# A change to a kernel

A Trainium2 kernel in raw Bass. Each change is traced through the code before it is run; then its result is given, and at the end why.

## The inputs

From the reference program:

~~~python
kernel_name = 'mk_decoder_preln_d2_seqx_r8_4a52e8'
~~~

The reference program's inputs, by name, type and shape:

~~~text
x: float32 [8, 256, 128]
ctx_1024: float32 [8, 256, 128]
L0_attn_ln_w: float32 [128]
L0_attn_ln_b: float32 [128]
L0_attn_W_in: float32 [128, 512]
L0_attn_conv_w: float32 [256, 1, 4]
L0_attn_conv_b: float32 [256]
L0_attn_W_xproj: float32 [256, 136]
L0_attn_W_dt: float32 [8, 256]
L0_attn_b_dt: float32 [256]
L0_attn_A_log: float32 [256, 64]
L0_attn_D: float32 [256]
L0_attn_W_out: float32 [256, 128]
L0_xattn_Wq: float32 [128, 1024]
L0_xattn_Wk: float32 [128, 1024]
L0_xattn_Wv: float32 [128, 1024]
L0_xattn_Wk_ip: float32 [128, 1024]
L0_xattn_Wv_ip: float32 [128, 1024]
L0_xattn_Wk_ap: float32 [128, 1024]
L0_xattn_Wv_ap: float32 [128, 1024]
L0_xattn_Wo: float32 [1024, 128]
L0_xattn_bo: float32 [128]
L0_xattn_rel_k: float32 [33, 64]
L0_xattn_rel_v: float32 [33, 64]
L0_xattn_alpha: float32 []
L0_xattn_beta: float32 []
L0_ffn_shared_up: float32 [512, 128]
L0_ffn_shared_gate: float32 [512, 128]
L0_ffn_shared_down: float32 [128, 512]
L0_ffn_routed_up: float32 [7, 512, 128]
L0_ffn_routed_gate: float32 [7, 512, 128]
L0_ffn_routed_down: float32 [7, 128, 512]
L0_ffn_router_w: float32 [7, 128]
L1_attn_Wq: float32 [128, 128]
L1_attn_bq: float32 [128]
L1_attn_Wk: float32 [128, 128]
L1_attn_bk: float32 [128]
L1_attn_Wv: float32 [128, 128]
L1_attn_bv: float32 [128]
L1_attn_temperature: float32 [16, 1, 1]
L1_xattn_wq: float32 [128, 128]
L1_xattn_wk: float32 [128, 128]
L1_xattn_wv: float32 [128, 128]
L1_xattn_wo: float32 [128, 128]
L1_ffn_w_fc: float32 [512, 128]
L1_ffn_b_fc: float32 [512]
L1_ffn_w_proj: float32 [128, 512]
L1_ffn_b_proj: float32 [128]
~~~

## The kernel

This version passes the check below. Parts that the changes do not touch are left out, as marked.

~~~python
import numpy as np
from contextlib import ExitStack
import concourse.bass as bass
import concourse.mybir as mybir
F32 = mybir.dt.float32
BF16 = mybir.dt.bfloat16
ALU = mybir.AluOpType
ACT = mybir.ActivationFunctionType
AX_X = mybir.AxisListType.X
P = 128
B, L, D = 8, 256, 128
TILES = B * 2
TOK = B * L
BANK = 512
EPS = 1e-5
class Chain:
    def __init__(self, engine, sem):
        self.engine, self.sem, self.count = engine, sem, 0
    def link(self, instruction):
        self.count += 1
        instruction.then_inc(self.sem, 1)
        self.engine.wait_ge(self.sem, self.count)
def stage_semaphores(nc, ctx, prefix):
    taken = []
    def sem(name):
        taken.append(nc.alloc_semaphore(name=prefix + name))
        return taken[-1]
# ... lines 28 to 51 left out
        ins = nc.scalar.activation(norm.squares[:, t, :], x[:, t, :], ACT.Square, bias=norm.neg_mean[:, t:t + 1],
                                   accum_out=norm.var[:, t:t + 1])
# ... lines 54 to 70 left out
        ins = nc.vector.tensor_scalar(xn[:, t, :], x[:, t, :], norm.neg_mean[:, t:t + 1], norm.rs[:, t:t + 1],
                                      ALU.add, ALU.mult)
        if t % 4 == 3:
            ins.then_inc(norm.xn_ready, 1)
def after(engine, sem, count):
    if not isinstance(count, int) or count > 0:
        engine.wait_ge(sem, count)
# ... lines 78 to 97 stand in the diff
        w_out = sb("w_out", [P, CT, D])
        ln_wb = sb("ln_wb", [P, 2])
        cols_in = sb("cols_in", [P, CT, TAPS + 3])
        conv_w, conv_b = cols_in[:, :, 0:TAPS], cols_in[:, :, TAPS:TAPS + 1]
        dt_b, skip_d = cols_in[:, :, TAPS + 1], cols_in[:, :, TAPS + 2]
        a_neg = sb("a_neg", [P, CT, NS])
        rs2 = sb("rs2", [P, TILES])
        normed = sb("normed", [P, TILES, D])
        u = sb("u", [P, CT, TOK])
# ... lines 107 to 118 stand in the diff
        squares = work[3][:, 0:TOK].rearrange("p (n d) -> p n d", d=D)
# ... lines 120 to 173 stand in the diff
            nc.gpsimd.memset(norm.mhalf[:], -0.5).then_inc(norm.rs_step, 1)
            for q in range(4):
                r = slice(4 * q, 4 * q + 4)
# ... lines 177 to 180 left out
                chain.link(nc.gpsimd.tensor_tensor(rs2[:, r], norm.rs[:, r], norm.rs[:, r], ALU.mult))
                chain.link(nc.gpsimd.tensor_tensor(rs2[:, r], rs2[:, r], norm.var[:, r], ALU.mult))
                chain.link(nc.gpsimd.tensor_scalar(rs2[:, r], rs2[:, r], 1.0, EPS, ALU.mult, ALU.add))
# ... lines 184 to 192 stand in the diff
                chain.link(nc.gpsimd.tensor_scalar(delta[:, k, cols], delta[:, k, cols], 1.0, 1.0, ALU.mult, ALU.add))
                nc.gpsimd.tensor_tensor(gate[:, k, cols], gate[:, k, cols], delta[:, k, cols], ALU.mult)\
# ... lines 195 to 217 stand in the diff
            act.wait_ge(loaded, 16 * len(LOADS))
            nc.scalar.activation(a_neg[:], a_neg[:], ACT.Exp).then_inc(a_exp, 1)
            act.wait_ge(pad_zeroed, 2)
            act.wait_ge(norm.squared, 4)
            def turned_copy(q):
                act.wait_ge(turned, q + 1)
                nc.scalar.activation(
                    xn_t[:, q * BANK:(q + 1) * BANK].rearrange("p (b r h) -> p b h r", b=2, h=2),
                    banks[:, q, :].rearrange("p (b h r) -> p b h r", b=2, h=2), ACT.Identity,
                    scale=ln_wb[:, 0:1], bias=ln_wb[:, 1:2]).then_inc(xnt_ready, 1)
            turned_copy(1)
            for h in range(2):
                cols = slice(h * HALF, (h + 1) * HALF)
                for k in range(CT):
                    act.wait_ge(xi_done, h * CT + k + 1)
                    nc.scalar.activation(padded[k][:, 4 * h:4 * h + 4, TAPS - 1:], time(pairs[2 + k]), ACT.Copy)\
# ... lines 234 to 236 left out
                for k in range(CT):
                    act.wait_ge(z_done, h * CT + k + 1)
                    nc.scalar.activation(gate[:, k, cols], pairs[k], ACT.Copy, scale=0.5)
                    nc.scalar.activation(delta[:, k, cols], pairs[k], ACT.Tanh, scale=0.5).then_inc(z_tanh, 1)
# ... lines 241 to 251 stand in the diff
                for k in range(CT):
                    act.wait_ge(v_done, h * CT + k + 1)
                    nc.scalar.activation(work[2 + k][:, cols], pairs[k], ACT.Abs, bias=dt_b[:, k:k + 1])\
                        .then_inc(abs_done, 1)
                    act.wait_ge(gate_ready, h * CT + k + 1)
                    nc.scalar.activation(delta[:, k, cols], pairs[k], ACT.Relu, bias=dt_b[:, k:k + 1])
# ... lines 258 to 285 stand in the diff
            norm_means(nc, dve, norm, x_res[:])
            dve.wait_ge(norm.mean_ready, 4)
# ... lines 288 to 291 left out
            for q in range(4):
# ... lines 293 to 297 left out
                if q % 2 == 1:
                    dve.wait_ge(turned, q)
                    nc.vector.tensor_scalar(
                        xn_t[:, (q - 1) * BANK:q * BANK].rearrange("p (b r h) -> p b h r", b=2, h=2),
                        banks[:, q - 1, :].rearrange("p (b h r) -> p b h r", b=2, h=2),
                        ln_wb[:, 0:1], ln_wb[:, 1:2], ALU.mult, ALU.add).then_inc(xnt_ready, 1)
# ... lines 304 to 307 left out
            for h in range(2):
                cols = slice(h * HALF, (h + 1) * HALF)
                for k in range(CT):
                    dve.wait_ge(xi_copied, h * CT + k + 1)
                    acc, x_pad = time(u[:, k, cols]), padded[k][:, 4 * h:4 * h + 4, :]
                    chain.link(nc.vector.tensor_scalar(acc, x_pad[:, :, 0:L], conv_w[:, k, 0:1],
                                                       conv_b[:, k, :], ALU.mult, ALU.add))
                    for tap in range(1, TAPS):
                        ins = nc.vector.scalar_tensor_tensor(out=acc, in0=x_pad[:, :, tap:tap + L],
                                                             scalar=conv_w[:, k, tap:tap + 1], in1=acc,
# ... lines 318 to 321 left out
                for k in range(CT):
                    dve.wait_ge(tanh_done, h * CT + k + 1)
                    nc.vector.scalar_tensor_tensor(out=u[:, k, cols], in0=du[:, k, cols], scalar=1.0, in1=u[:, k, cols],
                                                   op0=ALU.add, op1=ALU.mult).then_inc(u_ready, 1)
            for t in range(TILES):
                ins = nc.vector.tensor_scalar(normed[:, t, :], x_res[:, t, :], norm.neg_mean[:, t:t + 1],
                                              norm.rs[:, t:t + 1], ALU.add, ALU.mult)
# ... lines 329 to 337 stand in the diff
                    dve.wait_ge(u_ready, h * CT + k + 1)
                    nc.vector.tensor_scalar(du[:, k, cols], work[2 + k][:, cols], 1.0, None, ALU.add).then_inc(one_added, 1)
                    dve.wait_ge(one_added, h * CT + k + 1)
                    nc.vector.scalar_tensor_tensor(out=lost, in0=du[:, k, cols], scalar=-1.0, in1=work[2 + k][:, cols],
                                                   op0=ALU.add, op1=ALU.subtract).then_inc(lost_ready, 1)
                for k in range(CT):
                    log = work[2 + k][:, cols]
                    dve.wait_ge(ln_done, h * CT + k + 1)
                    nc.vector.scalar_tensor_tensor(out=log, in0=du[:, k, cols], scalar=1.0, in1=log,
                                                   op0=ALU.is_gt, op1=ALU.mult).then_inc(log_ready, 1)
                for k in range(CT):
                    dve.wait_ge(log1p_ready, h * CT + k + 1)
                    chain.link(nc.vector.tensor_tensor(delta[:, k, cols], delta[:, k, cols], work[2 + k][:, cols], ALU.add))
# ... lines 351 to 375 stand in the diff
                        .then_inc(y_read, 1)
                dve.wait_ge(y_read, CT * (quarter + 1))
                dve.wait_ge(gate_ready, len(UNITS))
                nc.vector.tensor_tensor(u[:, :, cols], u[:, :, cols], gate[:, :, cols], ALU.mult).then_inc(gated, 1)
            def add_out(quarter):
                r = slice(4 * quarter, 4 * quarter + 4)
                dve.wait_ge(out_done, quarter + 1)
                dve.wait_ge(normed_ready, 1)
                nc.vector.tensor_tensor(normed[:, r, :], normed[:, r, :],
                                        banks[:, y_bank, :].rearrange("p (n d) -> p n d", d=D), ALU.add)\
# ... lines 386 to 399 stand in the diff
        def _(pe):
            pe.wait_ge(loaded, 16 * len(LOADS))
            def turn(half):
                for t in range(8 * half, 8 * half + 8):
                    if t % 4 == 0:
                        pe.wait_ge(norm.xn_ready, t // 4 + 1)
                    ins = nc.tensor.transpose(banks[:, t // 4, (t % 4) * P:(t % 4 + 1) * P], xn[:, t, :], ident[:])
                    if t % 4 == 3:
                        ins.then_inc(turned, 1)
            def project(dst, weights, rhs, h, done):
                for q in range(2):
                    for i, (w, r) in enumerate(zip(weights, rhs)):
                        ins = nc.tensor.matmul(dst[:, q * BANK:(q + 1) * BANK], w,
                                               r[:, h * HALF + q * BANK:h * HALF + (q + 1) * BANK],
                                               start=(i == 0), stop=(i == len(weights) - 1))
                ins.then_inc(done, 1)
            turn(0)
            for h in range(2):
                pe.wait_ge(xnt_ready, 2 * h + 2)
                for k in range(CT):
                    after(pe, xi_copied, (h - 1) * CT + k + 1)
                    project(pairs[2 + k], [w_in[:, k * P:(k + 1) * P]], [xn_t], h, xi_done)
                if h == 0:
                    turn(1)
                    pe.wait_ge(xnt_ready, 4)
                for k in range(CT):
                    after(pe, z_tanh, (h - 1) * CT + k + 1)
                    project(pairs[k], [w_in[:, DI + k * P:DI + (k + 1) * P]], [xn_t], h, z_done)
            us = [u[:, k, :] for k in range(CT)]
            for h in range(2):
                pe.wait_ge(u_ready, (h + 1) * CT)
# ... lines 431 to 457 stand in the diff
                    b, h = t // 2, t % 2
                    for k in range(CT):
                        ins = nc.tensor.matmul(banks[:, y_bank, (t % 4) * P:(t % 4 + 1) * P],
# ... lines 461 to 497 stand in the diff
    TEXT, IMG = 77, 16
    SEG = [(0, TEXT), (TEXT, TEXT + IMG), (TEXT + IMG, L)]
    NEAR = TEXT + MAXREL - 1
# ... lines 501 to 504 left out
    UNITS = 7
    BAND_ROWS = 7
    DEEP = 4
    LAG = 3
    with ExitStack() as ctx:
        def sb(name, shape, dt=F32):
            return ctx.enter_context(nc.sbuf_tensor("c_" + name, shape, dt))
        sem = stage_semaphores(nc, ctx, "c_")
        ident = sb("ident", [P, P])
# ... lines 514 to 536 left out
        y_t = [o_b[:].rearrange("p a n -> p (a n)")[:, c * 4 * NEAR:(c + 1) * 4 * NEAR]
# ... lines 538 to 543 left out
        banks = ctx.enter_context(nc.psum_tensor("c_banks", [P, 8, BANK], F32))
# ... lines 545 to 549 left out
        rel_k0_ready, tr_x, xnt_ready = sem("rel_k0_ready"), sem("tr_x"), sem("xnt_ready")
# ... lines 551 to 557 left out
        rel_staged, scored, max_done, exp_done, z_done, z_ready = (sem(n) for n in (
            "rel_staged", "scored", "max_done", "exp_done", "z_done", "z_ready"))
        normed, turned, t_copied, rel_saved, out_done, o_copied = (sem(n) for n in (
# ... lines 561 to 582 left out
        def _(sp):
            sp.dma_start(w_q, io["c_weights"][:, 0, :]).then_inc(loaded, 16)
            for dst, src in LOADS:
                sp.dma_start(dst[:], io[src]).then_inc(loaded, 16)
            sp.dma_start(weights[:, 1:7, :], io["c_weights"][:, 1:7, :]).then_inc(kv_loaded, 16)
            def load(b, slot, last=False):
                for c in range(2):
                    after(sp, pj_done[c], (b - 1) * UNITS + 1)
                sp.dma_start(ctx_in[:], io["c_ctx"][:, bass.ds(2 * b, 2), :]).then_inc(ctx_loaded, 16)
            batches(sp, load)
            sp.wait_ge(pj_done[0], UNITS * B)
            sp.wait_ge(pj_done[1], UNITS * B)
            sp.dma_start(band, io["c_band"]).then_inc(band_loaded, 16)
        @block.gpsimd
        def _(pool):
# ... lines 598 to 606 left out
            def body(b, slot, last=False):
                for n in range(H):
# ... lines 609 to 616 left out
                    elif n * BAND_ROWS < NEAR:
                        part = band[:, n * BAND_ROWS:min((n + 1) * BAND_ROWS, NEAR), :]
                        pool.wait_ge(band_loaded, 16)
                        nc.gpsimd.tensor_tensor(part, part, rel_v0[0:TEXT].unsqueeze(1).to_broadcast(part.shape),
                                                ALU.subtract).then_inc(band_ready, 1)
# ... lines 622 to 799 left out
        def _(pe):
# ... lines 801 to 814 left out
            def project(b, step):
                units = b * UNITS
                i = (step - 1) % 2
                if step == 0:
                    pe.wait_ge(ctx_loaded, b * 16 + 16)
                if step == 3 and isinstance(b, int) and b == 0:
                    pe.wait_ge(kv_loaded, 16)
                if step == 3:
                    pe.wait_ge(pj_copied[0], units + 1)
                    pe.wait_ge(pj_copied[1], units + 1)
                for c in range(2):
                    after(pe, pj_copied[c], units + step)
                    if isinstance(b, int) and b == 0 and step == 0:
                        pe.wait_ge(near_copied[c], PAIRS)
                    if step == 0:
                        ins = nc.tensor.transpose(pj[c][:, 0:P], ctx_in[:, c, :], ident[:])
                    elif step <= 2:
                        for a in range(2):
                            pair = 4 * i + 2 * c + a
                            ins = nc.tensor.matmul(pj[c][:, a * L:(a + 1) * L], w_q[:, pair * P:(pair + 1) * P],
                                                   xb[:, bass.ds(b, 1), :], start=True, stop=True)
                    elif step <= 4:
                        for a in range(2):
                            pair = 4 * i + 2 * c + a
                            for seg, (k0, k1) in enumerate(SEG):
                                ins = nc.tensor.matmul(pj[c][:, a * L + k0:a * L + k1],
                                                       w_k[:, seg, pair * P:(pair + 1) * P], ctx_t[:, k0:k1],
                                                       start=True, stop=True)
                    elif c == 0:
                        ins = nc.tensor.matmul(pj[0], ctx_t[:, P:L], w_v[:, 2, i * BANK:(i + 1) * BANK],
                                               start=True, stop=True)
                    else:
                        for seg in range(3):
                            ins = nc.tensor.matmul(pj[1], ctx_seg[:, seg, :], w_v[:, seg, i * BANK:(i + 1) * BANK],
                                                   start=(seg == 0), stop=(seg == 2))
                    ins.then_inc(pj_done[c], 1)
# ... lines 851 to 951 left out
def turn_tiles(nc, pe, src, ident, dst, done, ready=None):
# ... lines 953 to 955 left out
        ins = nc.tensor.transpose(dst[:, t // 4, (t % 4) * P:(t % 4 + 1) * P], src[:, t, :], ident)
        if t % 4 == 3:
            ins.then_inc(done, 1)
def experts_stage(nc, io, x_res):
# ... lines 960 to 962 left out
    with ExitStack() as ctx:
        def sb(name, shape, dt=F32):
            return ctx.enter_context(nc.sbuf_tensor("e_" + name, shape, dt))
        sem = stage_semaphores(nc, ctx, "e_")
        ident = sb("ident", [P, P])
# ... lines 968 to 975 left out
        top, total = sb("top", [P, 4, TILES]), sb("total", [P, TILES])
        silu = sb("silu", [P, 2, BANK])
        hidden = sb("hidden", [P, 2, FT, BANK])
        banks = ctx.enter_context(nc.psum_tensor("e_banks", [P, 8, BANK], F32))
        loaded, dve_step = sem("loaded"), sem("dve_step")
        logits_set, turned, xnt_ready, routed = (sem(n) for n in ("logits_set", "turned", "xnt_ready", "routed"))
        shifted, exp_done = sem("shifted"), sem("exp_done")
# ... lines 983 to 1121 left out
def channel_attention_stage(nc, io, x_res):
    H, DH = 16, 8
    with ExitStack() as ctx:
        def sb(name, shape, dt=F32):
            return ctx.enter_context(nc.sbuf_tensor("h_" + name, shape, dt))
        sem = stage_semaphores(nc, ctx, "h_")
        ident = sb("ident", [P, P])
# ... lines 1129 to 1142 left out
        banks = ctx.enter_context(nc.psum_tensor("h_banks", [P, 8, BANK], F32))
        s_bank = [banks[:, i, :].rearrange("p (a n) -> p a n", a=2) for i in range(2)]
        y_bank = [banks[:, 2 + i, 0:L] for i in range(2)]
        loaded, q_zeroed = sem("loaded"), sem("q_zeroed")
        turned, xnt_ready = sem("turned"), sem("xnt_ready")
        q_done, q_ready, kv_done, kv_ready, temp_ready = (sem(n) for n in (
            "q_done", "q_ready", "kv_done", "kv_ready", "temp_ready"))
        staged, scored, max_done, exp_done, z_done, q_scaled, out_done, y_added = (sem(n) for n in (
# ... lines 1151 to 1204 left out
        def _(dve):
# ... lines 1206 to 1218 left out
            def scale(b, slot, m):
# ... lines 1220 to 1246 left out
        def _(pe):
# ... lines 1248 to 1258 left out
            def read_out(b, slot, m):
                pe.wait_ge(q_scaled, b * H + (m + 1))
                if m == 0:
                    after(pe, y_added, b - 1)
                for a in range(2):
                    ins = nc.tensor.matmul(y_bank[slot], q_heads[:, a, m, :], e_b[:, m % 2, a, :],
                                           start=(m == 0 and a == 0), stop=(m == H - 1 and a == 1))
                ins.then_inc(out_done, 1)
# ... lines 1267 to 1280 left out
def correlation_stage(nc, io, x_res):
    H, DH = 16, 8
    LAGS, KEPT = L, int(np.floor(np.log(L)))
    C = B * D
    with ExitStack() as ctx:
        def sb(name, shape, dt=F32):
            return ctx.enter_context(nc.sbuf_tensor("a_" + name, shape, dt))
        sem = stage_semaphores(nc, ctx, "a_")
        ident = sb("ident", [P, P])
# ... lines 1290 to 1310 left out
        soft, total = sb("soft", [P, B, KEPT]), sb("total", [P, B])
# ... lines 1312 to 1316 left out
        banks = ctx.enter_context(nc.psum_tensor("a_banks", [P, 8, BANK], F32))
        loaded, ctx_loaded, cross_ready, dve_step = (sem(n) for n in ("loaded", "ctx_loaded", "cross_ready", "dve_step"))
# ... lines 1319 to 1321 left out
        v_done, v_ready, vo_done, vo_ready = (sem(n) for n in ("v_done", "v_ready", "vo_done", "vo_ready"))
# ... lines 1323 to 1501 left out
def quantized_ffn_stage(nc, io, x_res):
# ... lines 1503 to 1510 left out
    with ExitStack() as ctx:
        def sb(name, shape, dt=F32):
            return ctx.enter_context(nc.sbuf_tensor("f_" + name, shape, dt))
        sem = stage_semaphores(nc, ctx, "f_")
# ... lines 1515 to 1528 left out
        banks = ctx.enter_context(nc.psum_tensor("f_banks", [P, 6, BANK], F32))
        banks_b = ctx.enter_context(nc.psum_tensor("f_banks_b", [P, 2, 2 * BANK], BF16))
        loaded, dve_step = sem("loaded"), sem("dve_step")
# ... lines 1532 to 1539 left out
        def blocks(ap):
# ... lines 1541 to 1557 left out
        def _(act):
# ... lines 1559 to 1564 left out
            for t in range(STEPS + 3):
# ... lines 1566 to 1569 left out
                if t > 2:
# ... lines 1571 to 1573 left out
                    nc.scalar.activation(h_t[:, m % 2, :], banks_b[:, m % 2, :], ACT.Copy).then_inc(ht_ready, 1)
        @block.vector
        def _(dve):
# ... lines 1577 to 1591 left out
            quantize(blocks(w_pr[:]), blocks(w_pr_q[:]), amax_w[:, 1, :]).then_inc(wq_ready, 1)
# ... lines 1593 to 1602 left out
            for t in range(STEPS + 4):
                if t < STEPS:
                    dve.wait_ge(fc_done, t + 1)
                    after(dve, gelu_done, t - 1)
                    nc.vector.tensor_tensor(fc[:, t % 2, :].rearrange("p (a n) -> p a n", a=2),
                                            banks[:, 2 * (t % 2):2 * (t % 2) + 2, :],
                                            b_fc[:].unsqueeze(1).to_broadcast([P, 2, FF]), ALU.add).then_inc(fc_ready, 1)
# ... lines 1610 to 1615 left out
                if 2 <= t <= STEPS + 1:
# ... lines 1617 to 1620 left out
                    nc.vector.tensor_tensor(blocks(h_q[:, m % 2, :]), blocks(act_h[:, m % 3, :]),
                                            bcast(amax_h[:, m % 3, :], BLK), ALU.subtract).then_inc(hq_ready, 1)
# ... lines 1623 to 1630 left out
        def _(pe):
            pe.wait_ge(loaded, 16 * len(LOADS))
            for i in range(2):
                pe.wait_ge(wq_ready, i + 1)
                for f in range(FT):
                    part = w_fc_q[:, f, :] if i == 0 else w_pr_q[:, f * P:(f + 1) * P]
# ... lines 1637 to 1671 left out
def decoder(nc, io, out):
    STAGES = [mamba_stage, cross_attention_stage, experts_stage, channel_attention_stage, correlation_stage,
              quantized_ffn_stage]
    def rows(ap):
        return ap.rearrange("b (p h) d -> p b (h d)", h=2)
    with ExitStack() as ctx:
        x_res = ctx.enter_context(nc.sbuf_tensor("x_res", [P, TILES, D], F32))
        x_rows = x_res[:].rearrange("p (b h) d -> p b (h d)", h=2)
        with ExitStack() as step:
# ... lines 1681 to 1683 left out
            def _(sp):
                sp.dma_start(x_rows, rows(io["x"])).then_inc(x_loaded, 16)
                sp.wait_ge(x_loaded, 16)
        for stage in STAGES:
            stage(nc, io, x_res)
        with ExitStack() as step:
# ... lines 1690 to 1692 left out
            def _(sp):
                sp.dma_start(rows(out), x_rows).then_inc(x_stored, 16)
                sp.wait_ge(x_stored, 16)
def lay_out(i):
# ... lines 1697 to 1702 left out
    o["m_w_bc"] = chan(a["L0_attn_W_xproj"])
    o["m_w_dt"] = a["L0_attn_W_dt"]
# ... lines 1705 to 1715 stand in the diff
    o["c_bo"] = np.broadcast_to(x("bo"), (128, 128))
    near, text = 92, 77
# ... lines 1718 to 1720 left out
    o["c_rel_v0"] = np.concatenate([np.broadcast_to(x("rel_v")[0], (text, 64)), np.zeros((128 - text, 64), np.float32)])
    gates = np.zeros((128, 2, 3), np.float32)
# ... lines 1723 to 1746 left out
    parts = np.stack([cos, np.concatenate([last[:, None], sin[:, 1:]], axis=1)], axis=1)
# ... lines 1748 to 1779 left out
~~~

## The check

Each version is built for the chip and then run in the instruction-level simulator with its race detector on. The run must end, and the outputs must be finite and agree with the reference within bounds. A version can fail by a data race, a semaphore race, a deadlock, NaN or inf, wrong values, a read of memory that it has not written, or a refusal by the build. The simulator fills memory that was never written with NaN and refuses most reads of bytes that still belong to an earlier tile.

## Change 1, to the kernel above

~~~diff
--- before.py
+++ after.py
@@ -78,20 +78,20 @@
 def mamba_stage(nc, io, x_res):
     DI, NS, RANK, TAPS = 256, 64, 8, 4
     CT = DI // P
-    GROUP = 32
-    GROUPS = NS // GROUP
     HALF = TOK // 2
     QUARTER = TOK // 4
     QUARTERS = 4
     PADDED = L + TAPS - 1
     UNITS = [(h, k) for h in range(2) for k in range(CT)]
-    SEGS = [(quarter, g) for quarter in range(QUARTERS) for g in range(GROUPS)]
+    B_DEEP = 4
+    HC_DEEP = 4
+    BLOCKS = QUARTER // P
+    ROWS = RANK + NS
     with ExitStack() as ctx:
         def sb(name, shape, dt=F32):
             return ctx.enter_context(nc.sbuf_tensor("m_" + name, shape, dt))
         sem = stage_semaphores(nc, ctx, "m_")
         ident = sb("ident", [P, P])
-        select = sb("select", [P, GROUP, P], BF16)
         w_in = sb("w_in", [P, 2 * DI])
         w_bc = sb("w_bc", [P, CT, RANK + 2 * NS])
         w_dt = sb("w_dt", [RANK, DI])
@@ -107,12 +107,14 @@
         du = sb("du", [P, CT, TOK])
         delta = sb("delta", [P, CT, TOK])
         gate = sb("gate", [P, CT, TOK])
-        parts_b = sb("parts_b", [P, GROUPS, TOK], BF16)
-        parts_c = sb("parts_c", [P, GROUPS, TOK], BF16)
-        dt_r = sb("dt_r", [RANK, TOK])
+        low = sb("low", [ROWS, TOK])
+        b_dram = nc.dram_tensor("m_b_scratch", (NS, TOK), F32, kind="Internal").ap()
+        c_cols = sb("c_cols", [P, TOK // P, NS])
         work = [sb(f"work{i}", [P, B * PADDED]) for i in range(4)]
-        b_rows = sb("b_rows", [P, 2, QUARTER])
-        hi, mid, lo = (sb(n, [P, TOK], BF16) for n in ("hi", "mid", "lo"))
+        b_rows = sb("b_rows", [P, B_DEEP, QUARTER])
+        hc = sb("hc", [P, HC_DEEP, 3 * DI])
+        y_last = sb("y_last", [P, 2, DI])
+        y_t = sb("y_t", [P, 3 * DI])
         banks = ctx.enter_context(nc.psum_tensor("m_banks", [P, 8, BANK], F32))
         pairs = [banks[:, 2 * i:2 * i + 2, :].rearrange("p a n -> p (a n)") for i in range(4)]
         xn = work[2][:, 0:TOK].rearrange("p (n d) -> p n d", d=D)
@@ -120,54 +122,66 @@
         xn_t = work[3][:, 0:TOK]
         norm = Norm(sb, sem, squares)
         padded = [w[:, :].rearrange("p (b t) -> p b t", b=B) for w in work[0:2]]
-        residue = b_rows[:].rearrange("p a n -> p (a n)")
-        bx, state, hc = ([w[:, i * HALF:(i + 1) * HALF] for i in range(2)] for w in work[1:4])
-        decay, y_bank, b_row, c_row = pairs[0:2], 4, banks[:, 6, :], banks[:, 7, :]
+        bx, state = ([w[:, i * HALF:(i + 1) * HALF] for i in range(2)] for w in work[1:3])
+        decay, y_bank, turn_bank = pairs[0:2], 4, 6
         def time(ap):
             return ap.rearrange("p (b t) -> p b t", t=L)
         def over_k(ap):
             return ap.unsqueeze(1).to_broadcast([P, CT, QUARTER])
+        def turned_block(i):
+            return banks[:, turn_bank + i // 2, (i % 2) * DI:(i % 2 + 1) * DI]
+        def c_col(quarter, i, j):
+            return c_cols[:, quarter * BLOCKS + i, bass.ds(j, 1)]
         loaded = sem("loaded")
-        dve_step, pool_step, rest_zeroed = sem("dve_step"), sem("pool_step"), sem("rest_zeroed")
+        dve_step, pool_step = sem("dve_step"), sem("pool_step")
         rs2_step = sem("rs2_step")
-        turned, xnt_ready, xi_done, z_done, dtr_done, bc_done, v_done = (sem(n) for n in (
-            "turned", "xnt_ready", "xi_done", "z_done", "dtr_done", "bc_done", "v_done"))
+        turned, xnt_ready, xi_done, z_done, low_done, c_done, v_done = (sem(n) for n in (
+            "turned", "xnt_ready", "xi_done", "z_done", "low_done", "c_done", "v_done"))
         pad_zeroed, xi_copied, conv_done, tanh_done, u_ready = (sem(n) for n in (
             "pad_zeroed", "xi_copied", "conv_done", "tanh_done", "u_ready"))
         z_tanh, gate_ready = sem("z_tanh"), sem("gate_ready")
-        hi_done, residue_done, mid_done, lo_done = (sem(n) for n in ("hi_done", "residue_done", "mid_done", "lo_done"))
-        stacked = [sem("stacked0"), sem("stacked1")]
-        dtr_copied, abs_done, exp_done, one_added, lost_ready, ln_done, log_ready, log1p_ready = (sem(n) for n in (
-            "dtr_copied", "abs_done", "exp_done", "one_added", "lost_ready", "ln_done", "log_ready", "log1p_ready"))
+        low_copied, c_copied, abs_done, exp_done, one_added, lost_ready, ln_done, log_ready, log1p_ready = (sem(n) for n in (
+            "low_copied", "c_copied", "abs_done", "exp_done", "one_added", "lost_ready", "ln_done", "log_ready", "log1p_ready"))
         a_exp, normed_ready, scan_setup = sem("a_exp"), sem("normed_ready"), sem("scan_setup")
-        b_bank, b_copied, c_bank, decay_ready, bx_ready, scanned, hc_ready, summed = (sem(n) for n in (
-            "b_bank", "b_copied", "c_bank", "decay_ready", "bx_ready", "scanned", "hc_ready", "summed"))
-        y_read, gated, out_done, x_added = (sem(n) for n in ("y_read", "gated", "out_done", "x_added"))
+        b_stored = [sem("b_stored0"), sem("b_stored1")]
+        b_loaded = [sem(f"b_loaded{i}") for i in range(B_DEEP)]
+        decay_ready, bx_ready, scanned, upper_turned, lower_turned = (sem(n) for n in (
+            "decay_ready", "bx_ready", "scanned", "upper_turned", "lower_turned"))
+        upper_weighed, lower_weighed, last_added, summed = (sem(n) for n in (
+            "upper_weighed", "lower_weighed", "last_added", "summed"))
+        yt_copied, y_turned, y_read, gated, out_done, x_added = (sem(n) for n in (
+            "yt_copied", "y_turned", "y_read", "gated", "out_done", "x_added"))
         block = ctx.enter_context(nc.Block())
         LOADS = [(ident, "ident"), (w_in, "m_w_in"), (ln_wb, "m_ln"), (cols_in, "m_cols"), (w_bc, "m_w_bc"),
-                 (w_dt, "m_w_dt"), (a_neg, "m_a_log"), (w_out, "m_w_out"), (select, "select")]
-        def units(engine, step, segment):
-            n0 = segment * GROUP
-            def rest():
-                with engine.Fori(2, GROUP - 1, 2) as j:
-                    step(j, j + n0, 0)
-                    step(j + 1, j + (n0 + 1), 1)
-            step(0, n0, 0)
-            step(1, n0 + 1, 1)
-            return rest
+                 (w_dt, "m_w_dt"), (a_neg, "m_a_log"), (w_out, "m_w_out")]
+        def steps(engine, step, quarter, deep, peel):
+            n0 = quarter * NS
+            for j in range(peel):
+                step(quarter, j, n0 + j, j % deep)
+            with engine.Fori(peel, NS - deep + 1, deep) as j:
+                for i in range(deep):
+                    step(quarter, j + i, j + (n0 + i), (peel + i) % deep)
+        def before(quarter, j):
+            if isinstance(j, int) and j < 0:
+                return quarter - 1, j + NS
+            return quarter, j
         @block.sync
         def _(sp):
             for dst, src in LOADS:
                 sp.dma_start(dst[:], io[src]).then_inc(loaded, 16)
             for h in range(2):
                 cols = slice(h * HALF, (h + 1) * HALF)
-                for i, (part, ready) in enumerate(((hi, hi_done), (mid, mid_done), (lo, lo_done))):
-                    sp.wait_ge(ready, h + 1)
-                    for m, parts in enumerate((parts_b, parts_c)):
-                        for g in range(GROUPS):
-                            r0 = m * NS + g * GROUP
-                            sp.dma_start(parts[i * GROUP:(i + 1) * GROUP, g, cols], part[r0:r0 + GROUP, cols])\
-                                .then_inc(stacked[h], 16)
+                sp.wait_ge(low_copied, h + 1)
+                sp.dma_start(b_dram[:, cols], low[RANK:, cols]).then_inc(b_stored[h], 16)
+            def fetch(quarter, j, n, slot):
+                after(sp, bx_ready, n - (B_DEEP - 1))
+                sp.dma_start(b_rows[:, slot, :],
+                             b_dram[bass.ds(j, 1), quarter * QUARTER:(quarter + 1) * QUARTER]
+                             .to_broadcast([P, QUARTER])).then_inc(b_loaded[slot], 16)
+            for quarter in range(QUARTERS):
+                if quarter % 2 == 0:
+                    sp.wait_ge(b_stored[quarter // 2], 16)
+                steps(nc.sync, fetch, quarter, B_DEEP, B_DEEP)
         @block.gpsimd
         def _(pool):
             chain = Chain(pool, pool_step)
@@ -184,9 +198,6 @@
                 chain.link(nc.gpsimd.tensor_tensor(rs2[:, r], rs2[:, r], norm.mhalf[:, r], ALU.pow))
                 nc.gpsimd.tensor_tensor(rs2[:, r], rs2[:, r], norm.rs[:, r], ALU.mult).then_inc(rs2_step, 1)
             pool.wait_ge(rs2_step, 4)
-            nc.gpsimd.memset(parts_b[3 * GROUP:P, :, :], 0.0).then_inc(rest_zeroed, 1)
-            nc.gpsimd.memset(parts_c[3 * GROUP:P, :, :], 0.0).then_inc(rest_zeroed, 1)
-            pool.wait_ge(rest_zeroed, 2)
             for i, (h, k) in enumerate(UNITS):
                 cols = slice(h * HALF, (h + 1) * HALF)
                 pool.wait_ge(z_tanh, i + 1)
@@ -195,23 +206,20 @@
                     .then_inc(gate_ready, 1)
             for h in range(2):
                 cols = slice(h * HALF, (h + 1) * HALF)
-                pool.wait_ge(residue_done, h + 1)
-                pool.wait_ge(mid_done, h + 1)
-                nc.gpsimd.tensor_tensor(lo[:, cols], residue, mid[:, cols], ALU.subtract).then_inc(lo_done, 1)
                 for k in range(CT):
                     log = work[2 + k][:, cols]
                     pool.wait_ge(log_ready, h * CT + k + 1)
                     nc.gpsimd.tensor_tensor(log, log, work[k][:, h * 4 * PADDED:h * 4 * PADDED + HALF],
                                             ALU.subtract).then_inc(log1p_ready, 1)
             pool.wait_ge(scan_setup, 1)
-            for s, (quarter, g) in enumerate(SEGS):
+            def weigh(quarter, j, n, slot):
                 cols = slice(quarter * QUARTER, (quarter + 1) * QUARTER)
-                def weigh(j, n, slot):
-                    after(pool, scanned, n - 1)
-                    pool.wait_ge(b_copied, n + 1)
-                    nc.gpsimd.tensor_tensor(bx[slot].rearrange("p (k n) -> p k n", k=CT), du[:, :, cols],
-                                            over_k(b_rows[:, slot, :]), ALU.mult).then_inc(bx_ready, 1)
-                units(nc.gpsimd, weigh, s)()
+                after(pool, scanned, n - 1)
+                pool.wait_ge(b_loaded[slot], (n - slot) * (16 // B_DEEP) + 16)
+                nc.gpsimd.tensor_tensor(bx[slot % 2].rearrange("p (k n) -> p k n", k=CT), du[:, :, cols],
+                                        over_k(b_rows[:, slot, :]), ALU.mult).then_inc(bx_ready, 1)
+            for quarter in range(QUARTERS):
+                steps(nc.gpsimd, weigh, quarter, B_DEEP, B_DEEP)
         @block.scalar
         def _(act):
             norm_squares(nc, act, norm, x_res[:])
@@ -241,11 +249,9 @@
                     act.wait_ge(conv_done, h * CT + k + 1)
                     nc.scalar.activation(du[:, k, cols], u[:, k, cols], ACT.Tanh).then_inc(tanh_done, 1)
             def first_rows(h):
-                cols = slice(h * HALF, (h + 1) * HALF)
-                act.wait_ge(dtr_done, h + 1)
-                nc.scalar.activation(dt_r[:, cols], pairs[2][0:RANK, :], ACT.Copy).then_inc(dtr_copied, 1)
-                act.wait_ge(bc_done, h + 1)
-                nc.scalar.activation(hi[:, cols], pairs[3], ACT.Copy).then_inc(hi_done, 1)
+                act.wait_ge(low_done, h + 1)
+                nc.scalar.activation(low[:, h * HALF:(h + 1) * HALF], pairs[2 + h][0:ROWS, :], ACT.Copy)\
+                    .then_inc(low_copied, 1)
             first_rows(0)
             for h in range(2):
                 cols = slice(h * HALF, (h + 1) * HALF)
@@ -258,28 +264,52 @@
                     act.wait_ge(abs_done, h * CT + k + 1)
                     nc.scalar.activation(work[2 + k][:, cols], work[2 + k][:, cols], ACT.Exp, scale=-1.0)\
                         .then_inc(exp_done, 1)
-                act.wait_ge(residue_done, h + 1)
-                nc.scalar.activation(mid[:, cols], residue, ACT.Copy).then_inc(mid_done, 1)
                 if h == 0:
                     first_rows(1)
                 for k in range(CT):
                     act.wait_ge(one_added, h * CT + k + 1)
                     act.wait_ge(lost_ready, h * CT + k + 1)
                     nc.scalar.activation(work[2 + k][:, cols], du[:, k, cols], ACT.Ln).then_inc(ln_done, 1)
+            act.wait_ge(c_done, 1)
+            nc.scalar.activation(c_cols[:].rearrange("p i n -> p (i n)"), pairs[2], ACT.Copy).then_inc(c_copied, 1)
+            act.wait_ge(c_copied, 1)
             act.wait_ge(scan_setup, 1)
-            for s, (quarter, g) in enumerate(SEGS):
+            def decays(quarter, j, n, slot):
                 cols = slice(quarter * QUARTER, (quarter + 1) * QUARTER)
-                def decays(j, n, slot):
-                    after(act, bx_ready, n - 1)
-                    act.wait_ge(b_bank, n + 1)
-                    nc.scalar.activation(b_rows[:, slot, :], b_row, ACT.Copy).then_inc(b_copied, 1)
-                    after(act, scanned, n - 1)
-                    for k in range(CT):
-                        ins = nc.scalar.activation(time(decay[slot])[:, 2 * k:2 * k + 2, 1:],
-                                                   time(delta[:, k, cols])[:, :, 1:], ACT.Exp,
-                                                   scale=a_neg[:, k, bass.ds(j + g * GROUP, 1)])
-                    ins.then_inc(decay_ready, 1)
-                units(nc.scalar, decays, s)()
+                after(act, scanned, n - 1)
+                for k in range(CT):
+                    ins = nc.scalar.activation(time(decay[slot % 2])[:, 2 * k:2 * k + 2, 1:],
+                                               time(delta[:, k, cols])[:, :, 1:], ACT.Exp,
+                                               scale=a_neg[:, k, bass.ds(j, 1)])
+                ins.then_inc(decay_ready, 1)
+            def weigh_c(quarter, j, n, slot):
+                quarter, j = before(quarter, j)
+                act.wait_ge(upper_turned, n + 1)
+                after(act, summed, n - (HC_DEEP - 1))
+                nc.scalar.activation(hc[:, slot, 2 * DI:3 * DI], turned_block(2), ACT.Identity,
+                                     scale=c_col(quarter, 2, j)).then_inc(upper_weighed, 1)
+                act.wait_ge(lower_turned, n + 1)
+                for i in range(2):
+                    ins = nc.scalar.activation(hc[:, slot, i * DI:(i + 1) * DI], turned_block(i), ACT.Identity,
+                                               scale=c_col(quarter, i, j))
+                ins.then_inc(lower_weighed, 1)
+            def copy_y(quarter):
+                act.wait_ge(summed, (quarter + 1) * NS)
+                after(act, y_turned, quarter)
+                nc.scalar.activation(y_t[:], banks[:, y_bank:y_bank + 2, :].rearrange("p a n -> p (a n)")[:, 0:3 * DI],
+                                     ACT.Copy).then_inc(yt_copied, 1)
+            def act_step(quarter, j, n, slot):
+                decays(quarter, j, n, slot)
+                if isinstance(n, int) and n < 2:
+                    return
+                if isinstance(j, int) and j == 2 and quarter > 0:
+                    copy_y(quarter - 1)
+                weigh_c(quarter, j - 2, n - 2, (slot - 2) % HC_DEEP)
+            for quarter in range(QUARTERS):
+                steps(nc.scalar, act_step, quarter, HC_DEEP, 2 * HC_DEEP)
+            for j in range(NS - 2, NS):
+                weigh_c(QUARTERS - 1, j, (QUARTERS - 1) * NS + j, j % HC_DEEP)
+            copy_y(QUARTERS - 1)
         @block.vector
         def _(dve):
             chain = Chain(dve, dve_step)
@@ -329,9 +359,6 @@
             ins.then_inc(normed_ready, 1)
             for h in range(2):
                 cols = slice(h * HALF, (h + 1) * HALF)
-                dve.wait_ge(hi_done, h + 1)
-                after(dve, lo_done, h)
-                nc.vector.tensor_tensor(residue, pairs[3], hi[:, cols], ALU.subtract).then_inc(residue_done, 1)
                 for k in range(CT):
                     lost = work[k][:, h * 4 * PADDED:h * 4 * PADDED + HALF]
                     dve.wait_ge(exp_done, h * CT + k + 1)
@@ -351,25 +378,27 @@
                     chain.link(nc.vector.tensor_tensor(du[:, k, cols], delta[:, k, cols], u[:, k, cols], ALU.mult))
             nc.vector.memset(time(banks[:, 0:4, :].rearrange("p a n -> p (a n)"))[:, :, 0:1], 0.0)\
                 .then_inc(scan_setup, 1)
-            def read_out(n, slot):
-                dve.wait_ge(scanned, n + 1)
-                dve.wait_ge(c_bank, n + 1)
-                after(dve, summed, n - 1)
-                nc.vector.tensor_tensor(hc[slot].rearrange("p (k n) -> p k n", k=CT),
-                                        state[slot].rearrange("p (k n) -> p k n", k=CT),
-                                        over_k(c_row), ALU.mult).then_inc(hc_ready, 1)
-            def scan_only(n, slot):
-                after(dve, hc_ready, n - 1)
+            def add_last(quarter, j, n):
+                quarter, j = before(quarter, j)
+                total = y_last[:, quarter % 2, :]
+                dve.wait_ge(upper_turned, n + 1)
+                dve.wait_ge(upper_weighed, n + 1)
+                if isinstance(j, int) and j == 0:
+                    ins = nc.vector.tensor_scalar(total, turned_block(3), c_col(quarter, 3, j), None, ALU.mult)
+                else:
+                    dve.wait_ge(last_added, n)
+                    ins = nc.vector.scalar_tensor_tensor(out=total, in0=turned_block(3), scalar=c_col(quarter, 3, j),
+                                                         in1=total, op0=ALU.mult, op1=ALU.add)
+                ins.then_inc(last_added, 1)
+            def scan(n, slot):
+                after(dve, lower_turned, n - 1)
                 dve.wait_ge(decay_ready, n + 1)
                 dve.wait_ge(bx_ready, n + 1)
                 nc.vector.tensor_tensor_scan(state[slot], decay[slot], bx[slot], 0.0, ALU.mult, ALU.add)\
                     .then_inc(scanned, 1)
-            def scan(j, n, slot):
-                scan_only(n, slot)
-                read_out(n, slot)
             def gate_y(quarter):
                 cols = slice(quarter * QUARTER, (quarter + 1) * QUARTER)
-                dve.wait_ge(summed, (quarter + 1) * NS)
+                dve.wait_ge(y_turned, quarter + 1)
                 for k in range(CT):
                     nc.vector.scalar_tensor_tensor(out=u[:, k, cols], in0=u[:, k, cols], scalar=skip_d[:, k:k + 1],
                                                    in1=banks[:, y_bank + k, :], op0=ALU.mult, op1=ALU.add)\
@@ -386,14 +415,19 @@
                     .then_inc(x_added, 1)
                 dve.wait_ge(x_added, quarter + 1)
                 nc.vector.tensor_tensor(x_res[:, r, :], x_res[:, r, :], normed[:, r, :], ALU.add)
-            def scan_first(j, n, slot):
-                scan_only(n, slot)
-                (gate_y if j == 0 else add_out)(n // NS - 1)
-                read_out(n, slot)
-            def peeled(j, n, slot):
-                (scan_first if isinstance(j, int) and n % NS < 2 and n >= NS else scan)(j, n, slot)
-            for s in range(len(SEGS)):
-                units(nc.vector, peeled, s)()
+            def dve_step_of(quarter, j, n, slot):
+                scan(n, slot)
+                if isinstance(j, int) and quarter > 0:
+                    if j == 3:
+                        gate_y(quarter - 1)
+                    elif j == 4:
+                        add_out(quarter - 1)
+                if not (isinstance(n, int) and n == 0):
+                    add_last(quarter, j - 1, n - 1)
+            dve.wait_ge(c_copied, 1)
+            for quarter in range(QUARTERS):
+                steps(nc.vector, dve_step_of, quarter, 2, 6)
+            add_last(QUARTERS - 1, NS - 1, QUARTERS * NS - 1)
             gate_y(QUARTERS - 1)
             add_out(QUARTERS - 1)
         @block.tensor
@@ -431,27 +465,45 @@
                 if h == 0:
                     pe.wait_ge(xi_copied, 2 * CT)
                     pe.wait_ge(z_tanh, 2 * CT)
-                else:
-                    pe.wait_ge(dtr_copied, h)
-                project(pairs[2][0:RANK, :], [w_bc[:, k, 0:RANK] for k in range(CT)], us, h, dtr_done)
-                after(pe, residue_done, h)
-                project(pairs[3], [w_bc[:, k, RANK:] for k in range(CT)], us, h, bc_done)
-                pe.wait_ge(dtr_copied, h + 1)
+                project(pairs[2 + h][0:ROWS, :], [w_bc[:, k, 0:ROWS] for k in range(CT)], us, h, low_done)
+                pe.wait_ge(low_copied, h + 1)
                 for k in range(CT):
                     after(pe, exp_done, (h - 1) * CT + k + 1)
-                    project(pairs[k], [w_dt[:, k * P:(k + 1) * P]], [dt_r[:]], h, v_done)
+                    project(pairs[k], [w_dt[:, k * P:(k + 1) * P]], [low[0:RANK, :]], h, v_done)
+            for i in range(TOK // P):
+                for k in range(CT):
+                    ins = nc.tensor.matmul(pairs[2][:, i * NS:(i + 1) * NS], u[:, k, i * P:(i + 1) * P], w_bc[:, k, ROWS:],
+                                           start=(k == 0), stop=(k == CT - 1))
+            ins.then_inc(c_done, 1)
             pe.wait_ge(scan_setup, 1)
-            pe.wait_ge(residue_done, 2)
-            pe.wait_ge(dtr_copied, 2)
-            pe.wait_ge(rest_zeroed, 2)
-            def rows(row, parts, quarter, g, j, done):
-                nc.tensor.matmul(row, select[:, j, :], parts[:, g, quarter * QUARTER:(quarter + 1) * QUARTER],
-                                 start=True, stop=True).then_inc(done, 1)
-            def add_up(quarter, slot, start, stop):
-                for k in range(CT):
-                    ins = nc.tensor.matmul(banks[:, y_bank + k, :], ident[:],
-                                           hc[slot][:, k * QUARTER:(k + 1) * QUARTER], start=start, stop=stop)
-                ins.then_inc(summed, 1)
+            pe.wait_ge(c_copied, 1)
+            def turn_state(n, slot):
+                pe.wait_ge(scanned, n + 1)
+                for blocks, free, done in (((2, 3), (upper_weighed, last_added), upper_turned),
+                                           ((0, 1), (lower_weighed,), lower_turned)):
+                    for sem_free in free:
+                        after(pe, sem_free, n)
+                    for i in blocks:
+                        for k in range(CT):
+                            ins = nc.tensor.transpose(turned_block(i)[:, k * P:(k + 1) * P],
+                                                      state[slot % 2][:, k * QUARTER + i * P:k * QUARTER + (i + 1) * P],
+                                                      ident[:])
+                    ins.then_inc(done, 1)
+            def add_up(n, slot, start=False, stop=False):
+                pe.wait_ge(upper_weighed, n + 1)
+                pe.wait_ge(lower_weighed, n + 1)
+                nc.tensor.matmul(banks[:, y_bank, :], ident[:], hc[:, slot, 0:2 * DI], start=start, stop=stop)
+                nc.tensor.matmul(banks[:, y_bank + 1, 0:DI], ident[:], hc[:, slot, 2 * DI:3 * DI], start=start, stop=stop)\
+                    .then_inc(summed, 1)
+            def turn_y(quarter):
+                pe.wait_ge(yt_copied, quarter + 1)
+                pe.wait_ge(last_added, (quarter + 1) * NS)
+                for i in range(BLOCKS):
+                    for k in range(CT):
+                        src = y_last[:, quarter % 2, k * P:(k + 1) * P] if i == 3 else \
+                            y_t[:, i * DI + k * P:i * DI + (k + 1) * P]
+                        ins = nc.tensor.transpose(banks[:, y_bank + k, i * P:(i + 1) * P], src, ident[:])
+                ins.then_inc(y_turned, 1)
             def project_out(quarter):
                 pe.wait_ge(gated, quarter + 1)
                 for t in range(4 * quarter, 4 * quarter + 4):
@@ -461,37 +513,37 @@
                                                u[:, k, b * L + h:(b + 1) * L:2], w_out[:, k, :],
                                                start=(k == 0), stop=(k == CT - 1))
                 ins.then_inc(out_done, 1)
-            pe.wait_ge(stacked[0], 16 * 12)
-            rows(b_row, parts_b, 0, 0, 0, b_bank)
-            rows(c_row, parts_c, 0, 0, 0, c_bank)
-            pe.wait_ge(b_copied, 1)
-            rows(b_row, parts_b, 0, 0, 1, b_bank)
-            for s, (quarter, g) in enumerate(SEGS):
-                n0 = s * GROUP
-                def place(j):
-                    if isinstance(j, int) and j >= GROUP:
-                        return (*SEGS[s + 1], j - GROUP) if s + 1 < len(SEGS) else None
-                    return quarter, g, j
-                def step(j, slot, start=False, stop=False):
-                    if place(j + 2):
-                        pe.wait_ge(b_copied, j + (n0 + 2))
-                        rows(b_row, parts_b, *place(j + 2), b_bank)
-                    pe.wait_ge(hc_ready, j + (n0 + 1))
-                    if place(j + 1):
-                        rows(c_row, parts_c, *place(j + 1), c_bank)
-                    add_up(quarter, slot, start, stop)
-                if quarter > 0 and g == 0:
+            def pe_step(quarter, j, n, slot):
+                turn_state(n, slot)
+                add_up(n - 1, (slot - 1) % HC_DEEP)
+            for quarter in range(QUARTERS):
+                n0 = quarter * NS
+                turn_state(n0, 0)
+                if quarter > 0:
+                    add_up(n0 - 1, (n0 - 1) % HC_DEEP, stop=True)
+                turn_state(n0 + 1, 1)
+                if quarter > 0:
+                    turn_y(quarter - 1)
+                turn_state(n0 + 2, 2)
+                if quarter > 0:
                     project_out(quarter - 1)
+                turn_state(n0 + 3, 3)
+                if quarter > 0:
                     pe.wait_ge(x_added, quarter)
-                for j in range(2):
-                    step(j, j, start=(g == 0 and j == 0))
-                with nc.tensor.Fori(2, GROUP - 5, 2) as j:
-                    step(j, 0)
-                    step(j + 1, 1)
-                if quarter == 1 and g == 1:
-                    pe.wait_ge(stacked[1], 16 * 12)
-                for j in range(GROUP - 4, GROUP):
-                    step(j, j % 2, stop=(g == GROUPS - 1 and j == GROUP - 1))
+                add_up(n0, 0, start=True)
+                turn_state(n0 + 4, 0)
+                add_up(n0 + 1, 1)
+                add_up(n0 + 2, 2)
+                turn_state(n0 + 5, 1)
+                add_up(n0 + 3, 3)
+                add_up(n0 + 4, 0)
+                for j in range(6, 8):
+                    pe_step(quarter, j, n0 + j, j % HC_DEEP)
+                with nc.tensor.Fori(8, NS - HC_DEEP + 1, HC_DEEP) as j:
+                    for i in range(HC_DEEP):
+                        pe_step(quarter, j + i, j + (n0 + i), i)
+            add_up(QUARTERS * NS - 1, HC_DEEP - 1, stop=True)
+            turn_y(QUARTERS - 1)
             project_out(QUARTERS - 1)
 def cross_attention_stage(nc, io, x_res):
     H, DH, MAXREL = 16, 64, 16
@@ -1705,11 +1757,6 @@
     o["m_w_out"] = chan(a["L0_attn_W_out"])
     o["m_a_log"] = chan(a["L0_attn_A_log"])
     o["ident"] = np.eye(128, dtype=np.float32)
-    sel = np.zeros((128, 32, 128), np.float32)
-    for part in range(3):
-        for j in range(32):
-            sel[part * 32 + j, j, :] = 1
-    o["select"] = sel.astype(np.dtype("bfloat16"))
     x = lambda n: a["L0_xattn_" + n]
     o["c_weights"] = np.stack([x(n) for n in ("Wq", "Wk", "Wk_ip", "Wk_ap", "Wv", "Wv_ip", "Wv_ap")], axis=1)
     o["c_wo"] = x("Wo").reshape(8, 128, 128).transpose(1, 0, 2)
~~~

### Trace

1. The diff, in order.
 - Constants: GROUP, GROUPS and SEGS go; B_DEEP = HC_DEEP = 4, BLOCKS = 512/128 = 4 and ROWS = 72 come.
 - Buffers: `select`, `parts_b`, `parts_c`, `dt_r`, `hi`, `mid`, `lo` go. `low` [72, 2048], DRAM `b_dram` [64, 2048], `c_cols` [128, 16, 64], `b_rows` with 4 slots, `hc` [128, 4, 768], `y_last` and `y_t` come. `bx` = work[1], `state` = work[2]; `turned_block` lies in banks 6 and 7.
 - Semaphores are renamed; `steps` and `before` replace `units`.
 - sync: stores B rows to DRAM and fetches broadcast rows.
 - gpsimd: loses the zeroing and `lo`; `weigh` waits on `b_loaded`.
 - scalar: `low`, `c_cols`, `decays`, `weigh_c`, `copy_y`.
 - vector: loses `residue`; gains `add_last`; `scan` waits on `lower_turned`.
 - tensor: projection of 72 rows, C by tokens, `turn_state`, `add_up`, `turn_y`.
 - host: `select` goes.

2. Space. Per partition 8+16+8+4+12 = 48 KiB leave; low 8, c_cols 4, b_rows 8, hc 12, y_last 2, y_t 3 = 37 KiB arrive. It shrinks. No printed line still names a removed buffer; any use of `select` in left-out stages cannot be judged.

3. Projection. `project(pairs[2 + h][0:ROWS, :], ...)` writes banks 4,5 for h=0 and 6,7 for h=1. Is either still being read? `pe.wait_ge(xi_copied, 2 * CT)` covers both pairs. `w_bc[:, k, 0:ROWS]` is dt then B, and `ROWS:` leaves 136-72 = 64 C columns. The v matmuls read `low[0:RANK, :]` after `low_copied` h+1, and pairs[k] is reused after `exp_done`, which follows ACT's Abs and Relu reads. Order across engines: ACT's `first_rows(1)` needs `low_done` 2; PE reaches it after v for h=0, which needs only `low_copied` 1. No cycle.

4. C by tokens. `pairs[2][:, i * NS:(i + 1) * NS]`, i=0..15, fills 1024 columns, eight groups per bank, none crossing. Each `start` clears the bank's bits, as the Trainium skill's PSUM page says; does that spoil another group? The k pair is innermost, so each group is finished before the next start. The old contents were copied (`low_copied`). ACT, PE and DVE all wait on `c_copied` before using the columns or the banks.

5. Removed waits. `residue_done`, `mid_done`, `lo_done` guarded only residue, hi, mid, lo and pairs[3]. Pairs[3] is now guarded by `low_copied` 2. Pool's log step still waits on `log_ready`, which DVE posts after `lost`. `rest_zeroed` went with its memsets.

6. B fetch. `b_stored[h]` takes one DMA, awaited at quarters 0 and 2; columns 0..1023 serve quarters 0 and 1. The store of half 1 may fly during quarter 0's fetches, but touches other columns. Slots: n=0..3 peeled, loop j=4..60 step 4, slot n%4. Pool waits `(n - slot) * 4 + 16`: n=0 gives 16, n=5 slot 1 gives 32, n=255 slot 3 gives 1024, matching 64 fetches of 16. Refill waits `bx_ready` >= n-3, meaning weigh n-4 has read the slot; that weigh waited for the slot's previous DMA, so no slot semaphore has two DMAs in flight. That meets the DMA page's warning.

7. bx, decay, state. `weigh` and `decays` wait `scanned` >= n-1, so n-2 is consumed. `scan` waits `lower_turned` >= n-1; PE turns the upper blocks first and the page on TensorE states that matmuls complete in order, so state n-2 is fully read. Column zero of decay is set by the memset behind `scan_setup`.

8. Banks 6 and 7. Blocks 0,1 are bank 6, blocks 2,3 bank 7. ACT reads block 2 and DVE block 3 of one bank: a collision? DVE's `dve.wait_ge(upper_weighed, n + 1)` puts it after ACT. PE's next upper write waits `upper_weighed` and `last_added` >= n; the lower one waits `lower_weighed` >= n. ACT's next read needs that upper write. Every pair is ordered.

9. hc and the sum. `weigh_c` n waits `summed` >= n-3, so slot n-4 was added. `add_up` waits both weighed counts. Slots on PE: n0..n0+4 are 0,1,2,3,0; n0+5 is added in the step j=6 as (2-1)%4 = 1. Loop j=8..60, i equals n%4; the last add is n=255, slot 3. Bank 4 takes 512 columns, bank 5 takes 256; `start` comes only at n0, and nothing else writes those banks in the quarter.

10. Indices. ACT's n-2 at quarter 1, j=0 gives `before(1,-2)` = (0, 62); DVE's j=0 gives (0, 63). In loops j is a register, at least 6. At j=1 `add_last` gets j=0 as an int and starts `total` afresh. Last ACT trips are 254 and 255, last `add_last` 255. `y_last[quarter % 2]` is rewritten two quarters on, after `gate_y` saw `y_turned`. DVE's running sum waits `last_added` >= n, closing the same-engine read-after-write.

11. Start-up deadlock? ACT does decays 0,1; DVE scans 0,1 and needs `upper_weighed` 1 for add_last(0). ACT step 2 needs `scanned` 1, then weighs 0 after turn(0). turn(1) needs `last_added` 1, now met. w(4) needs `summed` 1: add_up(0) precedes turn(4). w(5) needs 2: add_up(1) precedes turn(5). A middle trip n=30: turn(30) needs weighed 30, then add_up(29) needs the same 30.

12. Quarter boundary, n0=64. PE: turn(64), add_up(63), turn(65), turn_y(0), turn(66), project_out(0), turn(67), `x_added`. turn(65) needs w(64), which ACT runs after copy_y(0) at j=2; copy_y needs `summed` 64, met by add_up(63). turn_y has `yt_copied` 1 and `last_added` 64. DVE at j=3 scans 67 (needs `lower_turned` 66, met by turn(65)), then gate_y(0) with `y_turned` 1; project_out then has `gated` 1. DVE at j=4 scans 68, after turn(66), and add_out(0) needs `out_done` 1, issued before turn(67). w(67) needs `summed` 64, met; w(68) needs 65, add_up(64). No circle. Bank 4 passes copy_y, turn_y, gate_y, project_out, add_out, add_up(start), each behind `yt_copied`, `y_turned`, `gated`, `out_done`, `x_added`.

13. Layout at the end. turn_y places block i of y_t or y_last at columns i*128 of bank 4+k, so channel-major y of 512 tokens, the shape gate_y reads. y_t's column i*256+k*128 agrees with hc's order. copy_y(q) waits `y_turned` >= q before refilling y_t.

14. Operands. `c_col` is [128,1] in SBUF beside one PSUM input, legal on DVE and ACT; gpsimd reads only SBUF. fp32 transposes write fp32 PSUM.

15. Weighing: nothing was left open on any schedule. The riskiest new access is DVE's read of block 3 in the bank ACT also reads, closed by `dve.wait_ge(upper_weighed, n + 1)`. Remaining doubt lies in builder details of the broadcast DRAM fetch at a register row. The forecast is a pass.

Verdict before the run: it passes the check (chance of passing: 84 in 100).

### Result

The version passed the check. It also gave the right result on a Trainium2 chip.

## Why change 1 passed

A near version produced NaN or inf:

~~~text
NonfiniteError: m_banks has 16384 nan elements, 25%
~~~

From that version to this one:

~~~diff
--- before.py
+++ after.py
@@ -114,5 +114,5 @@
         b_rows = sb("b_rows", [P, B_DEEP, QUARTER])
         hc = sb("hc", [P, HC_DEEP, 3 * DI])
-        acc = sb("acc", [P, 2, DI])
+        y_last = sb("y_last", [P, 2, DI])
         y_t = sb("y_t", [P, 3 * DI])
         banks = ctx.enter_context(nc.psum_tensor("m_banks", [P, 8, BANK], F32))
@@ -381,5 +381,5 @@
             def add_last(quarter, j, n):
                 quarter, j = before(quarter, j)
-                total = acc[:, quarter % 2, :]
+                total = y_last[:, quarter % 2, :]
                 dve.wait_ge(upper_turned, n + 1)
                 dve.wait_ge(upper_weighed, n + 1)
@@ -501,5 +501,5 @@
                 for i in range(BLOCKS):
                     for k in range(CT):
-                        src = acc[:, quarter % 2, k * P:(k + 1) * P] if i == 3 else \
+                        src = y_last[:, quarter % 2, k * P:(k + 1) * P] if i == 3 else \
                             y_t[:, i * DI + k * P:i * DI + (k + 1) * P]
                         ins = nc.tensor.transpose(banks[:, y_bank + k, i * P:(i + 1) * P], src, ident[:])
~~~

The place that could most easily have broken is a Python name. Inside `_(dve)` the conv loop binds `acc, x_pad = time(u[:, k, cols]), padded[k]...`, and `add_last` is nested in that same function. In the near version `total = acc[:, quarter % 2, :]` therefore meant the last conv view of `u` (h=1, k=1; its second index has 4 places of 256 columns, so the shape still fits), while `turn_y` in `_(pe)`, which shows no binding of its own, read the SBUF tensor `acc`, which nothing wrote.

`turn_y` transposed those unwritten bytes as block 3, into columns 384 to 511 of `banks[:, y_bank + k, :]`. That is 128 of 512 columns, 25%, and 128 x 128 = 16384 elements: both figures of the message fit `gate_y`'s read of one bank. The message does not name that instruction, so it is the likely one.

Here `y_last = sb("y_last", [P, 2, DI])` is a name that no printed line rebinds. `add_last` writes it, and `pe.wait_ge(last_added, (quarter + 1) * NS)` orders `turn_y` behind the whole sum. The deciding rule is Python scoping, read from the code; the NaN fill comes from the check's description.

The trace in hindsight. The forecast was right. Steps 10 and 13 came nearest: they follow `y_last` from `add_last` to `turn_y`, but never ask whether the name means the same tensor in both engine functions, although `acc` is printed as a local there.

Step 9 is false in "nothing else writes those banks in the quarter": `turn_y` writes banks 4 and 5 and `project_out` writes bank 4 early in quarters 1 to 3, before `add_up(n0, 0, start=True)`. Step 12 lists them, so the conclusion holds.

Step 2 leaves other uses of `select` to left-out lines; the pass settles that, and step 15's doubt about the broadcast fetch at a register row.

To carry over. When a change adds a buffer that one engine's function writes and another's reads, check that neither function rebinds its name: Python then resolves the name, in nested helpers too, to the local value, and where the writing function rebinds it the shared tensor stays unwritten.
